# A change to a kernel

A Trainium2 kernel in raw Bass. Each change is traced through the code before it is run; then its result is given, and at the end why.

## The inputs

From the reference program:

~~~python
kernel_name = 'mk_prb_d1_jaxref_r8_9ae71d'
_drawn_inputs = setup_inputs
def setup_inputs(seed: int=0):
    np.random.seed(seed)
    _w = jnp.asarray
    def _L0_attn_setup():
        import jax, jax.numpy as jnp
        import numpy as np
        IN_DIM = 128
        OUT_DIM = 128
        key = jax.random.key(seed)
        ks = jax.random.split(key, 7)
        B, S = (4, 256)
        x = jax.random.normal(ks[0], (B, S, IN_DIM), dtype=jnp.float32)
        s = 1.0 / np.sqrt(IN_DIM)
        Wk = jax.random.uniform(ks[1], (OUT_DIM, IN_DIM), minval=-s, maxval=s, dtype=jnp.float32)
        Wq = jax.random.uniform(ks[2], (OUT_DIM, IN_DIM), minval=-s, maxval=s, dtype=jnp.float32)
        Wv = jax.random.uniform(ks[3], (OUT_DIM, IN_DIM), minval=-s, maxval=s, dtype=jnp.float32)
        bk = jax.random.uniform(ks[4], (OUT_DIM,), minval=-s, maxval=s, dtype=jnp.float32)
        bq = jax.random.uniform(ks[5], (OUT_DIM,), minval=-s, maxval=s, dtype=jnp.float32)
        bv = jax.random.uniform(ks[6], (OUT_DIM,), minval=-s, maxval=s, dtype=jnp.float32)
        return {'x': x, 'Wk': Wk, 'bk': bk, 'Wq': Wq, 'bq': bq, 'Wv': Wv, 'bv': bv}
    _L0_attn_in = _L0_attn_setup()
    def _L0_ffn_setup():
        import jax, jax.numpy as jnp
        import numpy as np
        D_MODEL = 128
        D_HIDDEN = 512
        NUM_BANKS = 16
        NUM_SELECTED = 2
        key = jax.random.key(seed)
        ks = jax.random.split(key, 7)
        s = 0.02
        return {'tensor': jax.random.normal(ks[0], (4, 128, D_MODEL), dtype=jnp.float32), 'Wr': jax.random.normal(ks[1], (D_MODEL, NUM_BANKS), dtype=jnp.float32) * s, 'br': jnp.zeros((NUM_BANKS,), dtype=jnp.float32), 'W1': jax.random.normal(ks[2], (NUM_BANKS, D_MODEL, D_HIDDEN), dtype=jnp.float32) * s, 'b1': jnp.zeros((NUM_BANKS, D_HIDDEN), dtype=jnp.float32), 'W2': jax.random.normal(ks[3], (NUM_BANKS, D_HIDDEN, D_MODEL), dtype=jnp.float32) * s, 'b2': jnp.zeros((NUM_BANKS, D_MODEL), dtype=jnp.float32)}
    _L0_ffn_in = _L0_ffn_setup()
    _d = {'L0_attn_x': _L0_attn_in['x'], 'L0_attn_Wk': _L0_attn_in['Wk'], 'L0_attn_bk': _L0_attn_in['bk'], 'L0_attn_Wq': _L0_attn_in['Wq'], 'L0_attn_bq': _L0_attn_in['bq'], 'L0_attn_Wv': _L0_attn_in['Wv'], 'L0_attn_bv': _L0_attn_in['bv'], 'L0_ffn_Wr': _L0_ffn_in['Wr'], 'L0_ffn_br': _L0_ffn_in['br'], 'L0_ffn_W1': _L0_ffn_in['W1'], 'L0_ffn_b1': _L0_ffn_in['b1'], 'L0_ffn_W2': _L0_ffn_in['W2'], 'L0_ffn_b2': _L0_ffn_in['b2']}
    _x0 = _d['L0_attn_x']
    _d['L0_attn_x'] = jax.random.normal(jax.random.fold_in(jax.random.key(seed), 1), (2, 1024, 128), dtype=_x0.dtype)
    del _x0
    return _d
def setup_inputs(seed=0):
    import zlib
    import numpy as np
    out = dict(_drawn_inputs(seed))
    spreads = {'L0_ffn_br': (0.0, 0.617), 'L0_ffn_b1': (0.0, 0.8), 'L0_ffn_b2': (0.0, 0.621)}
    factors = {'L0_attn_bk': 64.0,
     'L0_attn_bq': 30.672,
     'L0_ffn_Wr': 3.811,
     'L0_ffn_W1': 7.095,
     'L0_ffn_W2': 5.466,
     'L0_attn_Wq': 3.09}
    for name, (base, spread) in spreads.items():
        noise = np.random.default_rng([zlib.crc32(name.encode()), seed]).standard_normal(out[name].shape)
        drawn = base * np.exp(spread * noise) if base else spread * noise
        out[name] = jnp.asarray(drawn.astype(out[name].dtype))
    for name, factor in factors.items():
        out[name] = (out[name] * factor).astype(out[name].dtype)
    return out
~~~

## The kernel

This version passes the check below. Parts that the changes do not touch are left out, as marked.

~~~python
from contextlib import ExitStack
import concourse.bass as bass
from concourse import mybir
ALU = mybir.AluOpType
ACT = mybir.ActivationFunctionType
AX = mybir.AxisListType
F32 = mybir.dt.float32
F16 = mybir.dt.float16
I32 = mybir.dt.int32
P = 128
HUGE = 3.0e38
def attention_and_top2_experts(nc, x, Wk, bk, Wq, bq, Wv, bv, Wr, br, W1, b1, W2, b2, out):
    B, S, D = x.shape
    E = Wr.shape[1]
    HID = W1.shape[2]
    K = 2
    NT = B * S // P
    TB = S // P
    NCH = HID // P
    TILES = K * NT + E - 1
    EPS = 1e-5
    SCALE = float(D) ** -0.5
    G = 4
    NG = NT // G
    assert D == P and HID == NCH * P
    ROW = 2 * D + 4
    W1_HI, W1_LO, KIT_AT = 0, HID, 2 * HID
    W2_HI, W2_LO, SEL, B2F = 0, HID, 2 * HID, (2 * HID + P) // 2
    CF = B2F + D
    KIT = 2 * (CF + 1)
    EW = KIT_AT + KIT
    RAW = 6
    WG = 2
    NST, NHB, NYB = 6, 3, 4
# ... lines 35 to 41 stand in the diff
    with ExitStack() as ctx:
        def sb(name, shape, dt):
            return ctx.enter_context(nc.sbuf_tensor(name, shape, dt))
        def sem(name):
            return ctx.enter_context(nc.semaphore(name))
        xin = sb("xin", [P, NT, D], F32)
        xn = sb("xn", [P, NT, D], F32)
# ... lines 49 to 51 left out
        v = sb("v", [P, NT, D], F32)
        wts = sb("wts", [P, E, EW], F16)
        raw = sb("raw", [P, RAW, 2, HID], F32)
        probsT = sb("probsT", [P, 2, G * P], F32)
        wr = sb("wr", [P, E], F32)
        brb = sb("brb", [P, E], F32)
        bqk = sb("bqk", [P, 2], F32)
        bvb = sb("bvb", [P, D], F32)
        b1rows = sb("b1rows", [P, HID], F32)
        b1parts = sb("b1parts", [P, HID], F16)
# ... lines 62 to 66 left out
        ident = sb("ident", [P, P], F32)
        ident16 = sb("ident16", [P, P], F16)
        causal = sb("causal", [P, P], F32)
        before = sb("before", [P, P], F16)
        ones16 = sb("ones16", [P, P], F16)
        ones = sb("ones", [P, P], F32)
        tileno = sb("tileno", [P, TILES + 1], F32)
        scratch_i = sb("scratch_i", [P, TILES + 1], I32)
# ... lines 75 to 82 left out
        posi = sb("posi", [P, K, NT], I32)
        posr = sb("posr", [P, K, NT], I32)
        slotrow = sb("slotrow", [P, K, NT], I32)
        cnt = sb("cnt", [P, E], I32)
        ntile = sb("ntile", [P, E], I32)
        ntilef = sb("ntilef", [P, E], F32)
        cum = sb("cum", [P, E], F32)
        start = sb("start", [P, E], F32)
        expertf = sb("expertf", [1, TILES + 1], F32)
# ... lines 92 to 105 stand in the diff
        rsum = sb("rsum", [P, NT], F32)
        rinv = sb("rinv", [P, NT], F32)
# ... lines 108 to 110 left out
        stage_w, hid_w, xslot_w, ybuf_w = NST * KIT, NHB * 2 * HID, 3 * 2 * D, NYB * 2 * D
# ... lines 112 to 122 left out
        wqkv = early(3 * D).rearrange("p (n d) -> p n d", n=3)
        wqkvT = early(3 * D).rearrange("p (n d) -> p n d", n=3)
        b1cols = early(E * NCH).rearrange("p (e c) -> p e c", e=E)
        b1sq = early(E * NCH).rearrange("p (e c) -> p e c", e=E)
# ... lines 127 to 133 left out
        pairs = raw[:, 0:4, :, :].rearrange("p r w h -> p (r w h)").rearrange(
            "p (t k d) -> p t k d", k=K, d=D)
        slots_i = slot_space[:, :].bitcast(I32).rearrange(
            "p (t c) -> p t c", t=TILES)
        rows_i = slot_space[:, 0:K * NT * ROW].bitcast(I32).rearrange(
            "p (k t c) -> p k t c", k=K, t=NT)
        wts_f = wts[:, :, :].rearrange("p e c -> p (e c)").bitcast(F32).rearrange("p (e c) -> p e c", e=E)
        stage_f = space[:, 0:stage_w].bitcast(F32).rearrange(
            "p (s c) -> p s c", s=NST)
        wts_i = wts[:, :, :].rearrange("p e c -> p (e c)").bitcast(I32).rearrange("p (e c) -> p e c", e=E)
        stage_i = space[:, 0:stage_w].bitcast(I32).rearrange("p (s c) -> p s c", s=NST)
        pS = [ctx.enter_context(nc.psum_tensor(f"pS{n}", [P, 1024], F32)) for n in range(2)]
        pT = [ctx.enter_context(nc.psum_tensor(f"pT{n}", [P, 512], F32)) for n in range(2)]
        pO = [ctx.enter_context(nc.psum_tensor(f"pO{n}", [P, 512], F32)) for n in range(2)]
# ... lines 148 to 153 stand in the diff
        blank_sent = sem("blank_sent")
        rows_sent = sem("rows_sent")
        slots_in = [sem(f"slots_in{n}") for n in range(NXG)]
# ... lines 157 to 162 left out
        consts = sem("consts")
        pool_step = sem("pool_step")
        dve_step = sem("dve_step")
        wT_done = sem("wT_done")
        wT_copied = sem("wT_copied")
# ... lines 168 to 183 left out
        xbv_done = sem("xbv_done")
        sq_done = sem("sq_done")
# ... lines 186 to 193 stand in the diff
        exp_done = sem("exp_done")
        pt_done = sem("pt_done")
# ... lines 196 to 198 left out
        o_read = sem("o_read")
        xs_done = sem("xs_done")
        xs_copied = sem("xs_copied")
        l1_done = sem("l1_done")
        hi_done = sem("hi_done")
        lo_done = sem("lo_done")
# ... lines 205 to 213 left out
        def high_part(e):
            return wts[:, e, 0:4 * HID].rearrange("p (w a h) -> p w a h", w=2, a=2)[:, :, 0, :]
        def low_part(e):
            return wts[:, e, 0:4 * HID].rearrange("p (w a h) -> p w a h", w=2, a=2)[:, :, 1, :]
# ... lines 218 to 233 stand in the diff
                r = 2 * n % RAW
# ... lines 235 to 247 stand in the diff
                sp.dma_start(slots[:, a:z, :], slots_v[:, a:z, :]).then_inc(slots_in[n], 16)
            sp.wait_ge(expert_done, 1)
            sp.wait_ge(wlo_done, E)
            sp.wait_ge(b2_in, 16)
            for j in range(TILES):
                e = nc.s_assert_within(
                    sp.value_load(expert[0:1, j:j + 1]), 0, E - 1,
                    skip_runtime_bounds_check_because="a count of experts, held to E - 1 by a min")
                if j >= NST:
                    sp.wait_ge(y_done, j - NST + 1)
                sp.dma_start(stage_i[:, j % NST, :],
                             wts_i[:, bass.ds(e, 1), KIT_AT // 2:EW // 2].rearrange("p a c -> p (a c)")).then_inc(staged[j % NST], 16)
            for n in range(NYB):
                sp.wait_ge(y_sent[n], 16 * len(range(n, TILES, NYB)))
            for n in range(NYL):
                sp.dma_start(pairs[:, TYL * n:TYL * n + TYL, :, :],
                             pairs_v[:, TYL * n:TYL * n + TYL, :, :]).then_inc(pairs_in[n], 16)
            for n in range(NYL):
                sp.wait_ge(res_done, n + 1)
                sp.dma_start(out_v[:, TYL * n:TYL * n + TYL, :], xin[:, TYL * n:TYL * n + TYL, :]).then_inc(out_sent, 16)
            sp.wait_ge(out_sent, 16 * NYL)
        @block.gpsimd
        def _(pool):
            made = [0]
            def step(ins):
                made[0] += 1
                ins.then_inc(pool_step, 1)
                pool.wait_ge(pool_step, made[0])
            pool.memset(epsc[:, :], EPS)
# ... lines 277 to 282 stand in the diff
            pool.memset(before[:, :], 1.0)
            for e in range(E):
                pool.memset(rev[:, e, :], float(E - e))
# ... lines 286 to 288 left out
            step(pool.memset(ones[:, :], 1.0))
            pool.affine_select(out=before[:, :], in_=before[:, :], compare_op=ALU.is_gt, fill=0.0,
                               base=0, pattern=[[1, P]], channel_multiplier=-1)
            for k in range(K):
                pool.iota(rows_i[:, k, :, D:D + 2], pattern=[[K * P, NT], [0, 2]], base=k, channel_multiplier=K)
            pool.memset(causal[:, :], 0.0)
            step(pool.iota(scratch_i[:, :], pattern=[[1, TILES + 1]], base=0, channel_multiplier=0))
            pool.tensor_copy(tileno[:, :], scratch_i[:, :])
            pool.affine_select(out=causal[:, :], in_=causal[:, :], compare_op=ALU.is_ge, fill=-HUGE,
# ... lines 298 to 313 stand in the diff
            for t in range(NT):
# ... lines 315 to 320 stand in the diff
                pool.wait_ge(y_done, j + 1)
                pool.indirect_dma_start(pairs_dram, bass.IndirectOffsetOnAxis(ap=slots_i[:, j, D:D + 1], axis=0),
                                        ybuf[:, j % NYB, :], None, bounds_check=NT * P * K - 1,
# ... lines 324 to 339 stand in the diff
                nc.scalar.activation(std[:, G * g:G * g + G], mv[:, G * g:G * g + G, 1], ACT.Sqrt,
                                     bias=epsc[:, :]).then_inc(std_done, 1)
            def xT_copy(g):
                act.wait_ge(xT_done, g + 1)
                nc.scalar.copy(xT[:, G * P * g:G * P * (g + 1)], pT[g % 2][:, :]).then_inc(xT_copied, 1)
            def rows_hi(g):
                act.wait_ge(xn_done, g + 1)
                nc.scalar.copy(rows[:, 0, G * g:G * g + G, 0:D], xn[:, G * g:G * g + G, :]).then_inc(hi_rows, 1)
            for g in range(NG):
# ... lines 349 to 352 left out
            xT_copy(NG - 1)
            rows_hi(NG - 1)
            def squares(e):
# ... lines 356 to 364 stand in the diff
                    nc.scalar.activation(to[:, G * P * g:G * P * (g + 1)], pA(3 * g + n), ACT.Identity,
                                         bias=bqk[:, n:n + 1]).then_inc(proj_copied, 1)
# ... lines 367 to 382 stand in the diff
                if t >= 2:
                    act.wait_ge(pt_done, groups_until(t - 1))
                nc.scalar.activation(probs[:, t % 2, 0:n], pS[t % 2][:, 0:n], ACT.Exp, bias=negm[:, t:t + 1],
                                     scale=SCALE, accum_out=rsum[:, t:t + 1]).then_inc(exp_done, 1)
            def probsT_copy(t):
                u = groups_until(t)
                n = min(t % TB + 1, G) * P
                act.wait_ge(pt_done, u + 1)
# ... lines 391 to 403 stand in the diff
                    act.wait_ge(l1_done, j - 2)
                nc.scalar.copy(xslot[:, j % 3, :], pT[j % 2][:, :].bitcast(F16)[:, 0:2 * D]).then_inc(xs_copied, 1)
# ... lines 406 to 415 left out
        def _(dve):
            made = [0]
            def step(ins):
                made[0] += 1
                ins.then_inc(dve_step, 1)
                dve.wait_ge(dve_step, made[0])
            def moments(g):
                dve.wait_ge(x_in[g], 16)
                for t in range(G * g, G * g + G):
                    ins = dve.bn_stats(stats[:, t, :], xin[:, t, :])
                step(ins)
                for t in range(G * g, G * g + G):
                    ins = dve.bn_aggr(mv[:, t, :], stats[:, t, :])
                ins.then_inc(var_done, 1)
            def normalise(g):
                dve.wait_ge(std_done, g + 1)
                step(dve.reciprocal(rstd[:, G * g:G * g + G], std[:, G * g:G * g + G]))
                for t in range(G * g, G * g + G):
                    ins = dve.tensor_scalar(xn[:, t, :], xin[:, t, :], mv[:, t, 0:1], rstd[:, t:t + 1],
                                            ALU.subtract, ALU.mult)
                ins.then_inc(xn_done, 1)
            def rows_lo(g):
                dve.wait_ge(hi_rows, g + 1)
                step(dve.tensor_tensor(rows[:, 0, G * g:G * g + G, D:2 * D], xn[:, G * g:G * g + G, :],
# ... lines 440 to 445 stand in the diff
                    moments(g + 1)
                normalise(g)
# ... lines 448 to 454 stand in the diff
                return a[:, :, None].broadcast_to([P, E, NT])
            def over_experts(a):
                return a[:, None, :].broadcast_to([P, E, NT])
            def by_token(a):
                return a.rearrange("p e t -> p t e")
            step(dve.tensor_tensor(lg[:, :, :], pO[0][:, 0:NT * E].rearrange("p (t e) -> p e t", e=E),
                                   over_tiles(brb[:, :]), ALU.add))
            step(dve.tensor_reduce(best[:, 0, :], by_token(lg[:, :, :]), AX.X, ALU.max))
            for k, logits in enumerate((lg, lg2)):
                step(dve.tensor_tensor(hit[:, :, :], logits[:, :, :], over_experts(best[:, k, :]), ALU.is_equal))
                step(dve.tensor_tensor(hit[:, :, :], hit[:, :, :], rev[:, :, :], ALU.mult))
                step(dve.tensor_reduce(pick[:, :], by_token(hit[:, :, :]), AX.X, ALU.max))
                step(dve.tensor_tensor(oh[:, k, :, :], rev[:, :, :], over_experts(pick[:, :]), ALU.is_equal))
                if k == 0:
                    step(dve.scalar_tensor_tensor(out=lg2[:, :, :], in0=oh[:, 0, :, :], scalar=-HUGE,
                                                  in1=lg[:, :, :], op0=ALU.mult, op1=ALU.add))
                    step(dve.tensor_reduce(best[:, 1, :], by_token(lg2[:, :, :]), AX.X, ALU.max))
# ... lines 472 to 477 stand in the diff
            def flat(a):
                return a.rearrange("p e t -> p (e t)")
            step(dve.tensor_tensor_scan(flat(incl[:, :, :]), flat(keep[:, :, :]), total, 0.0, ALU.mult, ALU.add))
            step(dve.tensor_tensor(flat(pos[:, :, :]), flat(incl[:, :, :]), total, ALU.subtract))
            step(dve.tensor_tensor(flat(pos[:, :, :]), flat(pos[:, :, :]), rank, ALU.add))
            step(dve.tensor_scalar(cnt[:, :], incl[:, :, NT - 1], float(P - 1), None, ALU.add))
            step(dve.tensor_scalar(ntile[:, :], cnt[:, :], P.bit_length() - 1, None, ALU.logical_shift_right))
            step(dve.tensor_copy(ntilef[:, :], ntile[:, :]))
            step(dve.tensor_tensor_scan(cum[:, :], ones[:, 0:E], ntilef[:, :], 0.0, ALU.mult, ALU.add))
            step(dve.tensor_tensor(start[:, :], cum[:, :], ntilef[:, :], ALU.subtract))
            step(dve.scalar_tensor_tensor(out=pos[:, :, :], in0=over_tiles(start[:, :]), scalar=float(P),
                                          in1=pos[:, :, :], op0=ALU.mult, op1=ALU.add))
            for k in range(K):
                step(dve.tensor_tensor(hit[:, :, :], oh[:, k, :, :], pos[:, :, :], ALU.mult))
                step(dve.tensor_reduce(posk[:, k, :], by_token(hit[:, :, :]), AX.X, ALU.add))
            step(dve.tensor_copy(posi[:, :, :], posk[:, :, :]))
            dve.tensor_scalar(posr[:, :, :], posi[:, :, :], P.bit_length() - 1, None, ALU.logical_shift_right)
            step(dve.tensor_scalar(posi[:, :, :], posi[:, :, :], P - 1, None, ALU.bitwise_and))
            dve.scalar_tensor_tensor(out=slotrow[:, :, :], in0=posi[:, :, :], scalar=float(TILES),
                                     in1=posr[:, :, :], op0=ALU.mult, op1=ALU.add).then_inc(slotrow_done, 1)
            step(dve.tensor_tensor(past[:, :, :], cum[0:1, None, :].broadcast_to([1, TILES + 1, E]),
# ... lines 499 to 526 stand in the diff
            def row_max(t):
                i = t % TB
                sc = pS[t % 2]
                dve.wait_ge(s_done, t + 1)
                if i:
                    step(dve.tensor_reduce(m0[:, t:t + 1], sc[:, 0:i * P], AX.X, ALU.max))
                step(dve.tensor_tensor_reduce(out=sc[:, i * P:(i + 1) * P], in0=sc[:, i * P:(i + 1) * P],
                                              in1=causal[:, :], scale=1.0, scalar=m0[:, t:t + 1] if i else -HUGE,
                                              op0=ALU.add, op1=ALU.max, accum_out=m1[:, t:t + 1]))
                dve.tensor_scalar(negm[:, t:t + 1], m1[:, t:t + 1], -SCALE, None, ALU.mult).then_inc(max_done, 1)
            def probsT_copy(t):
                if t % TB + 1 > G:
                    n = (t % TB + 1 - G) * P
# ... lines 540 to 542 left out
                    dve.tensor_copy(probsT[:, 1, 0:n], pT[1][:, 0:n]).then_inc(pt_dve, 1)
            def attended(t):
# ... lines 545 to 580 stand in the diff
                if j >= NYB:
                    dve.wait_ge(y_sent[j % NYB], 16 * (j // NYB))
                dve.scalar_tensor_tensor(out=ybuf[:, j % NYB, :], in0=pO[j % 2][:, 0:D],
                                         scalar=stage_f[:, j % NST, CF:CF + 1],
                                         in1=stage_f[:, j % NST, B2F:B2F + D],
                                         op0=ALU.mult, op1=ALU.add).then_inc(y_done, 1)
            for j in range(TILES):
                dve.wait_ge(hi_done, j + 1)
                dve.scalar_tensor_tensor(out=hid[:, j % NHB, 1, :], in0=pA(j), scalar=0.0,
                                         in1=hid[:, j % NHB, 0, :], op0=ALU.max,
                                         op1=ALU.subtract).then_inc(lo_done, 1)
# ... lines 592 to 595 left out
            for n in range(NYL):
                dve.wait_ge(pairs_in[n], 16)
                for k in range(K):
                    for t in range(TYL * n, TYL * n + TYL):
                        ins = dve.scalar_tensor_tensor(out=xin[:, t, :], in0=pairs[:, t, k, :],
                                                       scalar=gate[:, k, t:t + 1], in1=xin[:, t, :],
                                                       op0=ALU.mult, op1=ALU.add)
                    if k == 0:
                        step(ins)
                ins.then_inc(res_done, 1)
# ... lines 606 to 611 stand in the diff
                    pe.wait_ge(xT_copied, g - 1)
                for i in range(G):
                    ins = pe.transpose(pT[g % 2][:, i * P:(i + 1) * P], xn[:, G * g + i, :], ident[:, :])
                ins.then_inc(xT_done, 1)
            def router(g):
                pe.wait_ge(xT_copied, g + 1)
                for t in range(G * g, G * g + G):
                    ins = pe.matmul(pO[0][:, t * E:(t + 1) * E], xT[:, t * P:(t + 1) * P], wr[:, :],
                                    start=True, stop=True)
                ins.then_inc(logits_done, 1)
# ... lines 622 to 635 stand in the diff
                    if 3 * g + n >= 4:
                        pe.wait_ge(proj_copied, 3 * g + n - 3)
                    if n < 2:
                        ins = pe.matmul(pA(3 * g + n), wqkvT[:, n, :], xT[:, cols], start=True, stop=True)
                    else:
                        for i in range(G):
                            t = G * g + i
                            ins = pe.matmul(pA(3 * g + 2)[:, i * D:(i + 1) * D], xT[:, t * P:(t + 1) * P],
                                            wqkvT[:, 2, :], start=True, stop=True)
# ... lines 645 to 655 stand in the diff
                    pe.wait_ge(exp_done, t - 1)
                if t == 0:
                    pe.wait_ge(proj_copied, 3 * NG)
                at = t // TB * S
                for a in range(0, n, 512):
                    z = min(a + 512, n)
                    ins = pe.matmul(pS[t % 2][:, a:z], qT[:, t * P:(t + 1) * P], kT[:, at + a:at + z],
                                    start=True, stop=True)
                ins.then_inc(s_done, 1)
            def probs_transposes(t):
                pe.wait_ge(exp_done, t + 1)
                if t >= 1:
                    pe.wait_ge(pt_act, t)
                    second = sum(u % TB + 1 > G for u in range(t))
                    if second:
                        pe.wait_ge(pt_dve, second)
                for a in range(0, t % TB + 1, G):
                    for j in range(a, min(a + G, t % TB + 1)):
                        ins = pe.transpose(pT[a // G][:, (j - a) * P:(j - a + 1) * P],
                                           probs[:, t % 2, j * P:(j + 1) * P], ident[:, :])
                    ins.then_inc(pt_done, 1)
            def attend(t):
                i = t % TB
# ... lines 679 to 716 stand in the diff
                pe.transpose(to[:, D:2 * D], slots[:, j, D:2 * D], ident16[:, :]).then_inc(xs_done, 1)
            def expert_of(j):
# ... lines 719 to 721 left out
            def result(r, c):
                s = stage[:, r % NST, :]
                y = pO[r % 2][:, 0:D]
# ... lines 725 to 729 left out
            def result_waits(r):
                pe.wait_ge(lo_done, r + 1)
                if r >= 2:
                    pe.wait_ge(y_done, r - 1)
# ... lines 734 to 741 stand in the diff
                    pe.matmul(bank[:, c * P:(c + 1) * P], b1parts[:, c:HID:NCH],
                              stage[:, j % NST, SEL:SEL + P], start=(c == 0), stop=False, skip_group_check=True)
                after = None
                for c in range(NCH):
# ... lines 746 to 750 left out
                    ins = pe.matmul(to, w_lo, x_hi, start=False, stop=(c == NCH - 1), skip_group_check=True)
# ... lines 752 to 760 left out
                ins.then_inc(l1_done, 1)
# ... lines 762 to 768 left out
            pe.wait_ge(b1_done, 1)
            pe.wait_ge(o_read, NT)
# ... lines 771 to 797 left out
~~~

## The check

Each version is built for the chip and then run in the instruction-level simulator with its race detector on. The run must end, and the outputs must be finite and agree with the reference within bounds. A version can fail by a data race, a semaphore race, a deadlock, NaN or inf, wrong values, a read of memory that it has not written, or a refusal by the build. The simulator fills memory that was never written with NaN and refuses most reads of bytes that still belong to an earlier tile.

## Change 1, to the kernel above

~~~diff
--- before.py
+++ after.py
@@ -35,7 +35,6 @@
     XG = 12
     NXG = -(-TILES // XG)
     NYL = 4
-    LEAD = 4
     TYL = NT // NYL
     slots_dram = nc.dram_tensor("slots_dram", (P * TILES, ROW), F16).ap()
     pairs_dram = nc.dram_tensor("pairs_dram", (NT * P * K, D), F32).ap()
@@ -92,14 +91,13 @@
         expert = sb("expert", [1, TILES + 1], I32)
         sumsq = sb("sumsq", [P, E], F32)
         b1sum = sb("b1sum", [P, E], F32)
-        nrm = sb("nrm", [P, E], F32)
         expo = sb("expo", [P, E], I32)
         expo2 = sb("expo2", [P, E], I32)
         pw = sb("pw", [P, E], I32)
-        inv = sb("inv", [P, E], F32)
         wscale = sb("wscale", [P, E], F32)
         b1s = sb("b1s", [P, 1], F32)
         b1tmp = sb("b1tmp", [P, E], F32)
+        diag = sb("diag", [P, E], F32)
         m0 = sb("m0", [P, NT], F32)
         m1 = sb("m1", [P, NT], F32)
         negm = sb("negm", [P, NT], F32)
@@ -148,6 +146,9 @@
         def pA(n):
             return pS[n % 4 // 2][:, 512 * (n % 2):512 * (n % 2) + 512]
         x_in = [sem(f"x_in{g}") for g in range(NG)]
+        router_in = sem("router_in")
+        proj_in = sem("proj_in")
+        b1cols_in = sem("b1cols_in")
         bias_in = sem("bias_in")
         b2_in = sem("b2_in")
         w_in = [sem(f"w_in{n}") for n in range(E // 2)]
@@ -186,8 +187,11 @@
         b1sum_done = sem("b1sum_done")
         sums_done = sem("sums_done")
         scale_done = sem("scale_done")
-        whi_done = sem("whi_done")
+        whi_act = sem("whi_act")
+        whi_pool = sem("whi_pool")
         wlo_done = sem("wlo_done")
+        b1s_done = sem("b1s_done")
+        b1hi_done = sem("b1hi_done")
         b1_done = sem("b1_done")
         s_done = sem("s_done")
         max_done = sem("max_done")
@@ -218,16 +222,28 @@
         block = ctx.enter_context(nc.Block())
         def groups_until(t):
             return sum(-(-(u % TB + 1) // G) for u in range(t))
-        def high_at(t):
-            return range(0, 3) if t == 0 else range(t + 2, t + 3) if t + 2 < E else range(0)
-        def low_at(t):
-            return range(0, 2) if t == 0 else range(t + 1, t + 2) if t + 1 < E else range(0)
-        def scales_at(t):
-            return [g for g in range(LEAD // WG, E // WG) if WG * g + WG - 1 - LEAD == t]
+        SQUARES = {4: (6, 7), 5: (8, 9), 6: (10,), 7: (11,), 8: (12, 13), 10: (14, 15)}
+        SCALES = {-1: (0, 1, 2), 5: (3,), 6: (4,), 8: (5,), 9: (6,), 11: (7,)}
+        HIGH = {0: (2, 3), 1: (4, 5), 5: (6,), 6: (7, 8), 7: (9,), 8: (10, 11)}
+        LOW = {0: (0,), 1: (1, 2), 2: (3, 4), 3: (5,), 6: (6, 7), 7: (8,), 8: (9, 10), 9: (11,), 10: (12,),
+               11: (13,), 12: (14,), 13: (15,)}
+        POOL_HIGH = (0, 1, 12, 13, 14, 15)
+        def sums_bank(g):
+            return pO[[t for t in SCALES if g in SCALES[t]][0] % 2]
         @block.sync
         def _(sp):
-            for g in range(NG):
+            def load_x(g):
                 sp.dma_start(xin[:, G * g:G * g + G, :], x_v[:, G * g:G * g + G, :]).then_inc(x_in[g], 16)
+            load_x(0)
+            load_x(1)
+            sp.dma_start(wr[:, :], Wr).then_inc(router_in, 16)
+            load_x(2)
+            sp.dma_start(brb[:, :], br.rearrange("(a e) -> a e", a=1).broadcast_to([P, E])).then_inc(router_in, 16)
+            load_x(3)
+            for n, w in enumerate((Wq, Wk, Wv)):
+                sp.dma_start(wqkv[:, n, :], w).then_inc(proj_in, 16)
+            sp.dma_start(bqk[:, 0:1], bq.rearrange("(p a) -> p a", a=1)).then_inc(proj_in, 16)
+            sp.dma_start(bqk[:, 1:2], bk.rearrange("(p a) -> p a", a=1)).then_inc(proj_in, 16)
             def load_weights(n):
                 if 2 * n >= RAW:
                     sp.wait_ge(wlo_done, 2 * n - RAW + 2)
@@ -235,13 +251,18 @@
                 sp.dma_start(raw[:, r:r + 2, 0, :], w1_v[:, 2 * n:2 * n + 2, :]).then_inc(w_in[n], 16)
                 sp.dma_start(raw[:, r:r + 2, 1, :], w2_v[:, 2 * n:2 * n + 2, :]).then_inc(w_in[n], 16)
             load_weights(0)
+            sp.dma_start(b1cols[:, :, :], b1.rearrange("e (p c) -> p e c", p=P)).then_inc(b1cols_in, 16)
+            load_weights(1)
+            load_weights(2)
+            sp.dma_start(bvb[:, :], bv.rearrange("(a d) -> a d", a=1).broadcast_to([P, D])).then_inc(bias_in, 16)
             sp.wait_ge(blank_made, 1)
+            for at in (0, 32):
+                sp.dma_start(b1rows[at:at + E, :], b1).then_inc(bias_in, 16)
             sp.dma_start(slots_v, blank[:, None, :].broadcast_to([P, TILES, ROW])).then_inc(blank_sent, 16)
-            for n in range(1, E // 2):
+            sp.dma_start(wts_f[:, :, KIT_AT // 2 + B2F:KIT_AT // 2 + B2F + D],
+                         b2.rearrange("(a e) d -> a e d", a=1).broadcast_to([P, E, D])).then_inc(b2_in, 16)
+            for n in range(RAW // 2, E // 2):
                 load_weights(n)
-                if n == 2:
-                    sp.dma_start(wts_f[:, :, KIT_AT // 2 + B2F:KIT_AT // 2 + B2F + D],
-                                 b2.rearrange("(a e) d -> a e d", a=1).broadcast_to([P, E, D])).then_inc(b2_in, 16)
             sp.wait_ge(rows_sent, 16 * K * NT)
             for n in range(NXG):
                 a, z = XG * n, min(XG * n + XG, TILES)
@@ -277,6 +298,7 @@
             step(pool.memset(ident[:, :], 0.0))
             pool.affine_select(out=ident[:, :], in_=ident[:, :], compare_op=ALU.not_equal, fill=1.0,
                                base=0, pattern=[[-1, P]], channel_multiplier=1).then_inc(ident_made, 1)
+            pool.memset(b1rows[:, :], 0.0)
             step(pool.memset(blank[:, :], 0.0))
             pool.iota(blank[:, :].bitcast(I32)[:, D:D + 1], pattern=[[0, 1]], base=1 << 20,
                       channel_multiplier=0).then_inc(blank_made, 1)
@@ -298,16 +320,26 @@
                                base=0, pattern=[[-1, P]], channel_multiplier=1)
             pool.tensor_copy(ident16[:, :], ident[:, :]).then_inc(consts, 1)
             pool.memset(b1parts[:, :], 0.0)
+            step(pool.tensor_copy(diag[:, :], ident[:, 0:E]))
+            pool.tensor_tensor(diag[:, :], diag[:, :], ident[:, 32:32 + E], ALU.add).then_inc(consts, 1)
             sel = wts[:, :, KIT_AT + SEL:KIT_AT + SEL + P]
             step(pool.memset(sel, 0.0))
             for half in range(2):
                 step(pool.affine_select(out=sel, in_=sel, compare_op=ALU.not_equal, fill=1.0,
                                         base=-32 * half, pattern=[[-1, E], [0, P]], channel_multiplier=1))
-            pool.wait_ge(bias_in, 16 * 11)
+            def high(n):
+                e = POOL_HIGH[n]
+                pool.wait_ge(scale_done, e // WG + 1)
+                pool.tensor_scalar(high_part(e), raw[:, e % RAW, :, :], wscale[:, e:e + 1], None,
+                                   ALU.mult).then_inc(whi_pool, 1)
+            pool.wait_ge(bias_in, 16 * 3)
             for g in range(NG):
                 pool.wait_ge(xn_done, g + 1)
-                for t in range(G * g, G * g + G):
-                    pool.tensor_tensor(xin[:, t, :], xin[:, t, :], bvb[:, :], ALU.add).then_inc(xbv_done, 1)
+                here = slice(G * g, G * g + G)
+                pool.tensor_tensor(xin[:, here, :], xin[:, here, :], bvb[:, None, :].broadcast_to([P, G, D]),
+                                   ALU.add).then_inc(xbv_done, 1)
+            for n in range(2):
+                high(n)
             pool.wait_ge(blank_sent, 16)
             pool.wait_ge(rows_done, NG)
             pool.wait_ge(slotrow_done, 1)
@@ -315,6 +347,8 @@
                 for k in range(K):
                     pool.indirect_dma_start(slots_dram, bass.IndirectOffsetOnAxis(ap=slotrow[:, k, t:t + 1], axis=0),
                                             rows[:, k, t, :], None).then_inc(rows_sent, 16)
+            for n in range(2, len(POOL_HIGH)):
+                high(n)
             for n in range(NXG):
                 pool.wait_ge(slots_in[n], 16)
             for j in range(TILES):
@@ -324,16 +358,6 @@
                                         oob_is_err=False).then_inc(y_sent[j % NYB], 16)
         @block.scalar
         def _(act):
-            act.dma_start(wr[:, :], Wr).then_inc(bias_in, 16)
-            act.dma_start(brb[:, :], br.rearrange("(a e) -> a e", a=1).broadcast_to([P, E])).then_inc(bias_in, 16)
-            act.dma_start(bqk[:, 0:1], bq.rearrange("(p a) -> p a", a=1)).then_inc(bias_in, 16)
-            act.dma_start(bqk[:, 1:2], bk.rearrange("(p a) -> p a", a=1)).then_inc(bias_in, 16)
-            act.dma_start(bvb[:, :], bv.rearrange("(a d) -> a d", a=1).broadcast_to([P, D])).then_inc(bias_in, 16)
-            act.dma_start(b1rows[0:E, :], b1).then_inc(bias_in, 16)
-            act.dma_start(b1rows[32:32 + E, :], b1).then_inc(bias_in, 16)
-            act.dma_start(b1cols[:, :, :], b1.rearrange("e (p c) -> p e c", p=P)).then_inc(bias_in, 16)
-            for n, w in enumerate((Wq, Wk, Wv)):
-                act.dma_start(wqkv[:, n, :], w).then_inc(bias_in, 16)
             act.wait_ge(ident_made, 1)
             def std_of(g):
                 act.wait_ge(var_done, g + 1)
@@ -356,9 +380,11 @@
                 act.wait_ge(w_in[e // 2], 32)
                 nc.scalar.activation(low_part(e), raw[:, e % RAW, :, :], ACT.Square, scale=16.0,
                                      accum_out=sumsq[:, e:e + 1]).then_inc(sq_done, 1)
+            squares(0)
+            squares(1)
             act.wait_ge(wT_done, 1)
             nc.scalar.copy(wqkvT[:, :, :], pO[1][:, 0:3 * D].rearrange("p (n d) -> p n d", n=3)).then_inc(wT_copied, 1)
-            act.wait_ge(bias_in, 16 * 11)
+            act.wait_ge(proj_in, 16 * 5)
             for g in range(NG):
                 for n, to in enumerate((qT, kT)):
                     act.wait_ge(proj_done, 3 * g + n + 1)
@@ -367,16 +393,16 @@
                 act.wait_ge(proj_done, 3 * g + 3)
                 nc.scalar.copy(v[:, G * g:G * g + G, :],
                                pA(3 * g + 2).rearrange("p (t d) -> p t d", t=G)).then_inc(proj_copied, 1)
-                if g < NG - 1:
-                    for e in range(2 * g, min(2 * g + 2, LEAD)):
-                        squares(e)
+                if g < 2:
+                    squares(2 * g + 2)
+                    squares(2 * g + 3)
             act.wait_ge(gap_done, 1)
             nc.scalar.activation(ex[:, :, :], ex[:, :, :], ACT.Exp)
             nc.scalar.activation(gap[:, :], gap[:, :], ACT.Exp).then_inc(ex_done, 1)
             def high(e):
                 act.wait_ge(scale_done, e // WG + 1)
                 nc.scalar.activation(high_part(e), raw[:, e % RAW, :, :], ACT.Copy,
-                                     scale=wscale[:, e:e + 1]).then_inc(whi_done, 1)
+                                     scale=wscale[:, e:e + 1]).then_inc(whi_act, 1)
             def softmax(t):
                 n = (t % TB + 1) * P
                 act.wait_ge(max_done, t + 1)
@@ -391,13 +417,19 @@
                 if t >= 1:
                     act.wait_ge(o_done, t)
                 nc.scalar.copy(probsT[:, 0, 0:n], pT[0][:, 0:n]).then_inc(pt_act, 1)
+            softmax(0)
+            softmax(1)
             for t in range(NT):
-                softmax(t)
-                if t + LEAD < E:
-                    squares(t + LEAD)
                 probsT_copy(t)
-                for e in high_at(t):
+                for e in SQUARES.get(t, ()):
+                    squares(e)
+                if t + 2 < NT:
+                    softmax(t + 2)
+                for e in HIGH.get(t, ()):
                     high(e)
+            act.wait_ge(b1s_done, 1)
+            nc.scalar.activation(b1parts[0:32 + E, :], b1rows[0:32 + E, :], ACT.Copy,
+                                 scale=b1s[0:32 + E, :]).then_inc(b1hi_done, 1)
             def xs_copy(j):
                 act.wait_ge(xs_done, j + 1)
                 if j >= 3:
@@ -440,6 +472,22 @@
                                        rows[:, 0, G * g:G * g + G, 0:D], ALU.subtract))
                 dve.tensor_copy(rows[:, 1, G * g:G * g + G, 0:2 * D],
                                 rows[:, 0, G * g:G * g + G, 0:2 * D]).then_inc(rows_done, 1)
+            def b1_norms():
+                dve.wait_ge(b1cols_in, 16)
+                step(dve.tensor_tensor(b1sq[:, :, :], b1cols[:, :, :], b1cols[:, :, :], ALU.mult))
+                step(dve.tensor_reduce(b1sum[:, :], b1sq[:, :, :], AX.X, ALU.add))
+                dve.tensor_scalar(b1sum[:, :], b1sum[:, :], 2.0 ** -120, None, ALU.max).then_inc(b1sum_done, 1)
+            def scales(g):
+                s = slice(WG * g, WG * g + WG)
+                dve.wait_ge(sums_done, g + 1)
+                step(dve.tensor_scalar(expo[:, s], sums_bank(g)[:, s].bitcast(I32), 1, None, ALU.logical_shift_right))
+                step(dve.tensor_scalar(expo2[:, s], expo[:, s], float(127 << 22), None, ALU.add))
+                step(dve.tensor_scalar(pw[:, s], expo2[:, s], 0xFF << 23, None, ALU.bitwise_and))
+                dve.tensor_scalar(wscale[:, s].bitcast(I32), pw[:, s], -1.0, float((254 + 13) << 23), ALU.mult,
+                                  ALU.add).then_inc(scale_done, 1)
+                dve.scalar_tensor_tensor(out=wts_f[:, s, KIT_AT // 2 + CF], in0=pw[:, s].bitcast(F32),
+                                         scalar=2.0 ** -26, in1=pw[:, s].bitcast(F32),
+                                         op0=ALU.mult, op1=ALU.mult)
             moments(0)
             for g in range(NG):
                 if g + 1 < NG:
@@ -448,7 +496,8 @@
                 if g:
                     rows_lo(g - 1)
             rows_lo(NG - 1)
-            dve.wait_ge(bias_in, 16 * 11)
+            b1_norms()
+            dve.wait_ge(router_in, 32)
             dve.wait_ge(consts, 1)
             dve.wait_ge(logits_done, NG)
             def over_tiles(a):
@@ -472,6 +521,7 @@
             dve.tensor_tensor(chosen[:, :, :], oh[:, 0, :, :], oh[:, 1, :, :], ALU.add).then_inc(chosen_done, 1)
             dve.tensor_tensor(ex[:, :, :], lg[:, :, :], over_experts(best[:, 0, :]), ALU.subtract)
             dve.tensor_tensor(gap[:, :], best[:, 1, :], best[:, 0, :], ALU.subtract).then_inc(gap_done, 1)
+            scales(0)
             dve.wait_ge(ranks_done, 1)
             rank = pO[0][:, 0:E * NT]
             total = pO[0][:, E * NT:2 * E * NT]
@@ -499,28 +549,17 @@
                                    tileno[0:1, :, None].broadcast_to([1, TILES + 1, E]), ALU.is_le))
             step(dve.tensor_reduce(expertf[:, :], past[:, :, :], AX.X, ALU.add))
             dve.tensor_scalar(expert[:, :], expertf[:, :], float(E - 1), None, ALU.min).then_inc(expert_done, 1)
+            scales(1)
+            scales(2)
             dve.wait_ge(ex_done, 1)
             step(dve.tensor_reduce(exsum[:, :], by_token(ex[:, :, :]), AX.X, ALU.add))
             step(dve.reciprocal(gate[:, 0, :], exsum[:, :]))
             dve.tensor_tensor(gate[:, 1, :], gate[:, 0, :], gap[:, :], ALU.mult)
-            def b1_norms():
-                step(dve.tensor_tensor(b1sq[:, :, :], b1cols[:, :, :], b1cols[:, :, :], ALU.mult))
-                dve.tensor_reduce(b1sum[:, :], b1sq[:, :, :], AX.X, ALU.add).then_inc(b1sum_done, 1)
-            def scales(g):
-                s = slice(WG * g, WG * g + WG)
-                dve.wait_ge(sums_done, g + 1)
-                step(dve.tensor_scalar(nrm[:, s], pO[1][:, 0:WG], 2.0 ** -120, None, ALU.max))
-                step(dve.tensor_scalar(expo[:, s], nrm[:, s].bitcast(I32), 23, None, ALU.logical_shift_right))
-                step(dve.tensor_scalar(expo2[:, s], expo[:, s], 127.0, None, ALU.add))
-                step(dve.tensor_scalar(pw[:, s], expo2[:, s], 1, 23, ALU.logical_shift_right,
-                                       ALU.logical_shift_left))
-                step(dve.reciprocal(inv[:, s], pw[:, s].bitcast(F32)))
-                dve.tensor_scalar(wscale[:, s], inv[:, s], 2.0 ** 13, None, ALU.mult).then_inc(scale_done, 1)
-                dve.scalar_tensor_tensor(out=wts_f[:, s, KIT_AT // 2 + CF], in0=pw[:, s].bitcast(F32),
-                                         scalar=2.0 ** -26, in1=pw[:, s].bitcast(F32),
-                                         op0=ALU.mult, op1=ALU.mult)
             def low(e):
-                dve.wait_ge(whi_done, e + 1)
+                if e in POOL_HIGH:
+                    dve.wait_ge(whi_pool, POOL_HIGH.index(e) + 1)
+                else:
+                    dve.wait_ge(whi_act, sum(a not in POOL_HIGH for a in range(e + 1)))
                 dve.wait_ge(scale_done, e // WG + 1)
                 dve.scalar_tensor_tensor(out=low_part(e), in0=raw[:, e % RAW, :, :], scalar=wscale[:, e:e + 1],
                                          in1=high_part(e), op0=ALU.mult, op1=ALU.subtract).then_inc(wlo_done, 1)
@@ -545,36 +584,32 @@
                 dve.wait_ge(exp_done, t + 1)
                 step(dve.reciprocal(rinv[:, t:t + 1], rsum[:, t:t + 1]))
                 dve.wait_ge(o_done, t + 1)
-                dve.wait_ge(xbv_done, t + 1)
-                dve.scalar_tensor_tensor(out=xin[:, t, :], in0=pO[0][:, 0:D], scalar=rinv[:, t:t + 1],
+                dve.wait_ge(xbv_done, t // G + 1)
+                dve.scalar_tensor_tensor(out=xin[:, t, :], in0=pO[t % 2][:, 0:D], scalar=rinv[:, t:t + 1],
                                          in1=xin[:, t, :], op0=ALU.mult, op1=ALU.add).then_inc(o_read, 1)
-            b1_norms()
-            for g in range(LEAD // WG):
-                scales(g)
+            def b1_factors():
+                dve.wait_ge(consts, 2)
+                step(dve.tensor_tensor(b1tmp[0:32 + E, :], wscale[0:32 + E, :], diag[0:32 + E, :], ALU.mult))
+                dve.tensor_reduce(b1s[0:32 + E, :], b1tmp[0:32 + E, :], AX.X, ALU.add).then_inc(b1s_done, 1)
             row_max(0)
+            row_max(1)
             for t in range(NT):
-                if t + 1 < NT:
-                    row_max(t + 1)
+                for g in SCALES.get(t, ()):
+                    scales(g)
                 probsT_copy(t)
-                attended(t)
-                for g in scales_at(t):
-                    scales(g)
-                for e in low_at(t):
+                if t + 2 < NT:
+                    row_max(t + 2)
+                if t:
+                    attended(t - 1)
+                for e in LOW.get(t, ()):
                     low(e)
-            hi_b, lo_b = b1parts[0:E, :], b1parts[32:32 + E, :]
-            for at in (0, 32):
-                dve.tensor_tensor(b1tmp[at:at + E, :], wscale[at:at + E, :], ident[at:at + E, at:at + E], ALU.mult)
-            step(dve.memset(b1s[:, :], 0.0))
-            for at in (0, 32):
-                ins = dve.tensor_reduce(b1s[at:at + E, :], b1tmp[at:at + E, :], AX.X, ALU.add)
-            step(ins)
-            for at in (0, 32):
-                ins = dve.tensor_scalar(b1rows[at:at + E, :], b1rows[at:at + E, :], b1s[at:at + E, :], None, ALU.mult)
-            step(ins)
-            step(dve.tensor_copy(hi_b, b1rows[0:E, :]))
-            step(dve.tensor_copy(lo_b, b1rows[32:32 + E, :]))
-            step(dve.tensor_tensor(b1rows[32:32 + E, :], b1rows[32:32 + E, :], lo_b, ALU.subtract))
-            dve.tensor_copy(lo_b, b1rows[32:32 + E, :]).then_inc(b1_done, 1)
+                if t == max(SCALES):
+                    b1_factors()
+            dve.wait_ge(b1hi_done, 1)
+            dve.scalar_tensor_tensor(out=b1parts[32:32 + E, :], in0=b1rows[32:32 + E, :],
+                                     scalar=b1s[32:32 + E, :], in1=b1parts[32:32 + E, :], op0=ALU.mult,
+                                     op1=ALU.subtract).then_inc(b1_done, 1)
+            attended(NT - 1)
             def y_of(j):
                 dve.wait_ge(l2_done, j + 1)
                 dve.wait_ge(staged[j % NST], 16 * (j // NST + 1))
@@ -606,6 +641,13 @@
         @block.tensor
         def _(pe):
             pe.wait_ge(ident_made, 1)
+            def weight_sums(g, z):
+                pe.wait_ge(sq_done, WG * z)
+                if g:
+                    pe.wait_ge(scale_done, g)
+                s = slice(WG * g, WG * z)
+                pe.matmul(sums_bank(g)[:, s], ones[:, :], sumsq[:, s], start=True, stop=False)
+                pe.matmul(sums_bank(g)[:, s], ones[:, :], b1sum[:, s], start=False, stop=True).then_inc(sums_done, z - g)
             def x_transposes(g):
                 pe.wait_ge(xn_done, g + 1)
                 if g >= 2:
@@ -622,14 +664,18 @@
             for g in range(NG):
                 x_transposes(g)
                 if g == 1:
-                    pe.wait_ge(bias_in, 16 * 11)
+                    pe.wait_ge(router_in, 32)
                 if g:
                     router(g - 1)
+            pe.wait_ge(proj_in, 16 * 5)
             for n in range(3):
                 ins = pe.transpose(pO[1][:, n * D:(n + 1) * D], wqkv[:, n, :], ident[:, :])
             ins.then_inc(wT_done, 1)
             router(NG - 1)
+            pe.wait_ge(consts, 1)
             pe.wait_ge(wT_copied, 1)
+            pe.wait_ge(b1sum_done, 1)
+            weight_sums(0, 1)
             for g in range(NG):
                 cols = slice(G * P * g, G * P * (g + 1))
                 for n in range(3):
@@ -645,11 +691,11 @@
                     ins.then_inc(proj_done, 1)
                 if g == 1:
                     pe.wait_ge(chosen_done, 1)
-                    pe.wait_ge(consts, 1)
                     m = chosen[:, :, :].rearrange("p e t -> p (e t)")
                     pe.matmul(pO[0][:, 0:E * NT], before[:, :], m, start=True, stop=True)
                     pe.matmul(pO[0][:, E * NT:2 * E * NT], ones16[:, :], m, start=True,
                               stop=True).then_inc(ranks_done, 1)
+            weight_sums(1, 3)
             def scores(t):
                 n = (t % TB + 1) * P
                 if t >= 2:
@@ -679,38 +725,33 @@
                 pe.wait_ge(pt_act, t + 1)
                 if i + 1 > G:
                     pe.wait_ge(pt_dve, sum(u % TB + 1 > G for u in range(t + 1)))
-                if t:
-                    pe.wait_ge(o_read, t)
-                else:
+                if t >= 2:
+                    pe.wait_ge(o_read, t - 1)
+                if t == 0:
                     pe.wait_ge(slotrow_done, 1)
+                for g in SCALES.get(t if t != 1 else -1, ()):
+                    pe.wait_ge(scale_done, g + 1)
                 for j in range(i + 1):
-                    ins = pe.matmul(pO[0][:, 0:D], probsT[:, j // G, j % G * P:(j % G + 1) * P],
+                    ins = pe.matmul(pO[t % 2][:, 0:D], probsT[:, j // G, j % G * P:(j % G + 1) * P],
                                     v[:, t // TB * TB + j, :], start=(j == 0), stop=(j == i))
                 ins.then_inc(o_done, 1)
-            def weight_sums(g):
-                pe.wait_ge(sq_done, WG * (g + 1))
-                pe.wait_ge(b1sum_done, 1)
-                if g:
-                    pe.wait_ge(scale_done, g)
-                s = slice(WG * g, WG * g + WG)
-                pe.matmul(pO[1][:, 0:WG], ones[:, :], sumsq[:, s], start=True, stop=False)
-                pe.matmul(pO[1][:, 0:WG], ones[:, :], b1sum[:, s], start=False, stop=True).then_inc(sums_done, 1)
-            for g in range(LEAD // WG):
-                weight_sums(g)
             scores(0)
             scores(1)
+            probs_transposes(0)
+            scores(2)
             for t in range(NT):
-                probs_transposes(t)
-                if t + 2 < NT:
-                    scores(t + 2)
+                if t + 1 < NT:
+                    probs_transposes(t + 1)
                 attend(t)
-                for g in scales_at(t):
-                    weight_sums(g)
+                if t + 3 < NT:
+                    scores(t + 3)
+                for g in SCALES.get(t + 1, ()):
+                    pe.wait_ge(o_read, t)
+                    weight_sums(g, g + 1)
             def slot_transposes(j):
-                pe.wait_ge(slots_in[j // XG], 16)
-                if j >= 2:
-                    pe.wait_ge(xs_copied, j - 1)
-                else:
+                if j % XG == 0:
+                    pe.wait_ge(slots_in[j // XG], 16)
+                if j < 2:
                     pe.wait_ge(pt_act, NT)
                 to = pT[j % 2][:, :].bitcast(F16)
                 pe.transpose(to[:, 0:D], slots[:, j, 0:D], ident16[:, :])
@@ -734,8 +775,6 @@
             def hidden(j, e, r):
                 pe.wait_ge(xs_copied, j + 1)
                 pe.wait_ge(staged[j % NST], 16 * (j // NST + 1))
-                if j >= 4:
-                    pe.wait_ge(lo_done, j - 3)
                 bank = pA(j)
                 x_hi, x_lo = xslot[:, j % 3, 0:D], xslot[:, j % 3, D:2 * D]
                 for c in range(NCH):
~~~

### Trace

1. Hunks in order.
 - `LEAD`, `nrm`, `inv` go; `diag` comes.
 - New semaphores `router_in`, `proj_in`, `b1cols_in`, `whi_act`, `whi_pool`, `b1s_done`, `b1hi_done`.
 - Tables `SQUARES`, `SCALES`, `HIGH`, `LOW`, `POOL_HIGH`, and `sums_bank` on `pO`.
 - Small loads move from ACT to SP; `b1rows` gets a Pool memset.
 - Pool builds `diag`, adds `bvb` per group of 4, and makes six high parts.
 - ACT reorders squares, softmax and high parts, and makes the b1 high part.
 - DVE moves `b1_norms` and `scales` earlier, with bit arithmetic; `attended` lags by one and uses `pO[t % 2]`.
 - PE batches `weight_sums`, runs transposes one tile ahead and scores three ahead.
 - The tail drops the `xs_copied` wait in `slot_transposes` and `lo_done` in `hidden`.

2. Sizes: NT=16, TB=8, NG=4, E=16, WG=2, TILES=47. The new `diag` replaces `nrm` and `inv` of the same size, so space shrinks.

3. Load counts. `router_in`: `wr` and `brb` give 32, waited as 32 by PE and DVE. `proj_in`: three weights and two `bqk` columns give 80, waited as `16 * 5`. `bias_in`: `bvb` and two `b1rows` loads give 48, waited by Pool as `16 * 3`. Each wait is for the full total, so no partial DMA count can satisfy it.

4. Does the `b1rows` memset race its DMA? The memset precedes `step(pool.memset(blank...))`, and SP waits for `blank_made` before the DMA. ACT later reads `b1rows` with no `bias_in` wait of its own. It waits `b1s_done`, which follows DVE's `xbv_done` waits, which follow Pool's `bias_in` 48. Closed.

5. b1 arithmetic: `diag[p,e]` is 1 for p=e and p=32+e. `b1s` is therefore the expert's scale on rows 0:16 and 32:48, and 0 on 16:32, where `b1rows` is 0 from the memset. ACT writes the fp16 high part on 0:48; DVE then writes `b1rows*b1s - high` on 32:48. All starts are 0 or 32. `b1parts` was zeroed before the `diag` step, and DVE waits `consts` 2. Closed. `wscale` of group 7 is written at t=11, and `row_max(13)` steps lie between it and `b1_factors`.

6. Scale bits. With exponent field e, `bits>>1` plus `127<<22` is `(e+127)<<22` plus half the mantissa. The mask keeps `(e+127)>>1` at bit 23. The add is fp32 and rounds low bits only; a carry at the top would merely double a power of two that every user shares. For a sum near 2^19, `pw` has field 136. Then `(267<<23) - (136<<23)` is `131<<23`, or 2^4, equal to the old 2^13/2^9. Both terms are multiples of 2^23 and exact in fp32. The largest `expo2`, about `273<<22`, fits int32. The `max` with 2^-120 on `b1sum` keeps the sum normal.

7. Early `weight_sums(0, 1)`: PE waits `consts`, `wT_copied`, `b1sum_done`, `sq_done` 2. ACT issues squares 0 and 1 before its `wT_done` wait, needing only `w_in[0]`. `b1_norms` follows `rows_lo(3)`, which needs `rows_hi(3)`, issued before the squares. No cycle. `pO[1]` has been emptied by the wT copy.

8. `weight_sums(1, 3)`: waits `sq_done` 6 (squares 2..5 come at g=0,1) and `scale_done` 1. It writes columns 2:6 of `pO[1]` with start=True. That clears the bank's bits, not data, by the Trainium skill's PSUM page, and group 0 has been read. It increments `sums_done` by 2, giving 3; DVE waits 2 and 3. Could the increment of 2 be refused? The skill's overview says compute semaphores increment by 1. The printed code shows no other compute increment above 1. This remains a doubt about the builder, not a demonstrated fault.

9. `pO` sharing. `attend(0)` waits `slotrow_done`, after the last rank read. `attend(1)` takes `SCALES[-1]` and waits `scale_done` 3, so groups 0..2 are read. Group 3: at PE t=4, after `attend(4)` in `pO[0]`, PE waits `o_read` 4 (tiles 0..3) and writes `pO[1]`. `attend(5)` waits `scale_done` 4. Groups 4,5,6,7 use banks 0,0,1,1 for t=6,8,9,11, always the bank opposite the preceding attend. Each is released by the same waits.

10. The attention cycle. Prologue: scores 0, 1, transposes 0, scores 2 after `exp_done` 1. PE trip t needs `exp_done` t+2, from ACT trip t-1, which needs `row_max(t+1)` of DVE trip t-1. `row_max(t+2)` needs `scores(t+2)` from PE trip t-1. `attend(t)` needs `o_read` t-1, from DVE trip t-1. At t=15, `o_read` 14 is `attended(13)` at DVE trip 14. Each of these chains goes back to an earlier trip. `softmax(t+2)` waits for transposes of tile t before refilling `probs[t%2]`. Transposes t+1 wait `pt_act` t+1 and the matching `pt_dve`, so `pT` is free. The DVE copy's waits are partly left out.

11. Weight pipeline. Loads 3..7 need `wlo_done` 2, 4, 6, 8, 10. Squares 6,7 at t=4 need load 3; low 0,1 are done by t=1. Squares 12,13 at t=8 need low 7 (t=6). Squares 14,15 at t=10 need low 9 (t=8). At DVE t=6, `low(7)` waits `whi_act` 6, made by ACT at t=6 after `softmax(8)`, whose `row_max(8)` precedes that low. `low(10)` at t=8 waits `whi_act` 9; `HIGH[8]` needs `scale_done` 6, made at the start of DVE t=8. `low(12)` waits `whi_pool` 3: Pool has issued the row scatters and needs `scale_done` 7, from t=9. Experts 14,15 need `scale_done` 8 (t=11), used at 12 and 13. No cycle, and low order is ascending.

12. Does the earlier `wlo_done` 16 let stage loads overwrite live data? `low(15)` comes at DVE t=13 after `row_max(15)`, so all scores have finished. `wqkvT` and `b1cols` are long dead. The aliases in the left-out lines cannot be checked further.

13. `xin` plus `bvb`: each of four Pool ops follows `xn_done`; DVE waits `t // G + 1`. Closed.

14. The tail. `slot_transposes(j)` rewrites `pT[j%2]`, read by `xs_copy(j-2)`. `hidden(j-2)` waits `xs_copied` j-1, so the bank is free if transposes j are issued after that wait. `hidden(j)` rewrites the bank of j-4; `result_waits(r)` waits `lo_done` r+1, enough once r reaches j-4. Three `hid` buffers suggest a shorter lag. The driving loop is left out. `slots_in` is waited once per group of 12, enough for ascending j.

15. Weighing: no printed line yields a fault. The riskiest new access is the sums in `pO` between attends, closed by `pe.wait_ge(o_read, t)` and the `scale_done` wait in `attend`. Residual doubts are the unseen tail order and the increment of 2. The forecast is a pass.

Verdict before the run: it passes the check (chance of passing: 80 in 100).

### Result

The version passed the check.

## Why change 1 passed

A near version failed with a data race:

~~~text
PsumBankConflict: PSUM bank conflict (core 0): PE WRITE(pO1) and the earlier Activation READ(pO1) both use PSUM bank 7, partitions 0-31, and nothing orders them: the earlier instruction is Activation instruction #15 and engine PE is only synchronized with Activation instructions through #14.
Prior Instruction I-1077 : ACT TensorCopy wait:S[wT_done]>=1 out=[dt.float32@space_set+384:[[4742, 128], [1, 384]]] in=[dt.float32@pO1_set:[[512, 128], [1, 384]]]  update:S[wT_copied]++1
[cut]
~~~

From that version to this one (the hunks that bear on the fault; 10 others are left out):

~~~diff
--- before.py
+++ after.py
@@ -674,6 +674,7 @@
             router(NG - 1)
             pe.wait_ge(consts, 1)
-            weight_sums(0)
             pe.wait_ge(wT_copied, 1)
+            pe.wait_ge(b1sum_done, 1)
+            weight_sums(0, 1)
             for g in range(NG):
                 cols = slice(G * P * g, G * P * (g + 1))
~~~

The easiest place to break is the first use of `pO[1]` for weight sums. ACT reads that bank in `nc.scalar.copy(wqkvT[:, :, :], pO[1][:, 0:3 * D]...)`, while PE now issues `weight_sums(0, 1)` before the projections. The line that orders them is `pe.wait_ge(wT_copied, 1)`, placed ahead of that call.

The near version called `weight_sums(0)` first and waited on `wT_copied` afterwards. The body of its `weight_sums` is not printed; in this version the `sq_done` wait of the first call covers only `squares(0)` and `squares(1)`, which ACT issues before the copy. The message fits: nothing orders PE's write to `pO1` after the read by ACT instruction #15, I-1077, because PE is synchronized with ACT only through #14. Separate columns would not help, because the deciding rule goes by bank and quadrant: the message names bank 7, partitions 0-31, and the Trainium skill's PSUM page states the rule.

Later sums are held as well. `weight_sums(1, 3)` waits for `scale_done` 1, so group 0 has been read. Before group 3 is written at PE trip 4, `pe.wait_ge(o_read, t)` covers tiles 0 to 3. `attend(1)` and `attend(5)` wait for `scale_done` 3 and 4 before reusing the bank. What the removal of those later waits alone would do was not run.

On a chip. No chip run of this version is shown, and a pass in the simulator leaves that open.

The trace in hindsight. The forecast was right. Step 7 decided it by listing `wT_copied` among the waits and noting that "`pO[1]` has been emptied by the wT copy"; step 9 closed the later groups. Step 15 ranked the sums between attends as riskiest, although the near version broke earlier, at the first sum. The pass settles step 8's doubt for this build: the increment `z - g` = 2, with DVE waiting for 2 and then 3, was accepted. Steps 10, 12 and 14 leaned partly on left-out lines: the waits in DVE's `probsT_copy`, the aliases, and the loop driving the tail. The simulator run supports their order for this checker only.

To carry over. When a matmul is moved earlier into a PSUM bank that another engine is still evacuating, check that the wait on that evacuation stands before the matmul on PE's queue; separate columns of the same bank do not replace it.
